# A change to a kernel

A Trainium2 kernel in raw Bass. Each change is traced through the code before it is run; then its result is given, and at the end why.

## The inputs

From the reference program:

~~~python
kernel_name = 'mk_seq_postln_d1_jaxref_r4_90f761'
_drawn_inputs = setup_inputs
def setup_inputs(seed: int=0):
    np.random.seed(seed)
    _w = jnp.asarray
    def _L0_attn_setup():
        import jax, jax.numpy as jnp
        import numpy as np
        NUM_HEADS = 16
        ATT_WINDOW = 128
        GLOBAL_SIZE = 64
        key = jax.random.key(seed)
        ks = jax.random.split(key, 10)
        B, S, HID = (1, 512, 256)
        w = lambda k: jax.random.normal(k, (HID, HID), jnp.float32) * 0.02
        b = lambda k: jax.random.normal(k, (HID,), jnp.float32) * 0.02
        return {'x': jax.random.normal(ks[0], (B, S, HID), jnp.float32), 'wq': w(ks[1]), 'bq': b(ks[2]), 'wk': w(ks[3]), 'bk': b(ks[4]), 'wv': w(ks[5]), 'bv': b(ks[6]), 'wo': w(ks[7]), 'bo': b(ks[8])}
    _L0_attn_in = _L0_attn_setup()
    def _L0_ffn_setup():
        import jax, jax.numpy as jnp
        import numpy as np
        B, T, D, E, H = (8, 512, 256, 8, 64)
        LN_EPS = 1e-05
        key = jax.random.key(seed)
        ks = jax.random.split(key, 4)
        return {'x': jax.random.normal(ks[0], (B, T, D), dtype=jnp.float32), 'Wg': jax.random.normal(ks[1], (E, D), dtype=jnp.float32) * 0.02, 'ln_scale': jnp.ones((E, D), dtype=jnp.float32), 'ln_bias': jnp.zeros((E, D), dtype=jnp.float32), 'W1': jax.random.normal(ks[2], (E, D, H), dtype=jnp.float32) * 0.02, 'b1': jnp.zeros((E, H), dtype=jnp.float32), 'W2': jax.random.normal(ks[3], (E, H, D), dtype=jnp.float32) * 0.02, 'b2': jnp.zeros((E, D), dtype=jnp.float32)}
    _L0_ffn_in = _L0_ffn_setup()
    _d = {'L0_attn_x': _L0_attn_in['x'], 'L0_attn_wq': _L0_attn_in['wq'], 'L0_attn_bq': _L0_attn_in['bq'], 'L0_attn_wk': _L0_attn_in['wk'], 'L0_attn_bk': _L0_attn_in['bk'], 'L0_attn_wv': _L0_attn_in['wv'], 'L0_attn_bv': _L0_attn_in['bv'], 'L0_attn_wo': _L0_attn_in['wo'], 'L0_attn_bo': _L0_attn_in['bo'], 'L0_ffn_Wg': _L0_ffn_in['Wg'], 'L0_ffn_ln_scale': _L0_ffn_in['ln_scale'], 'L0_ffn_ln_bias': _L0_ffn_in['ln_bias'], 'L0_ffn_W1': _L0_ffn_in['W1'], 'L0_ffn_b1': _L0_ffn_in['b1'], 'L0_ffn_W2': _L0_ffn_in['W2'], 'L0_ffn_b2': _L0_ffn_in['b2']}
    _x0 = _d['L0_attn_x']
    _d['L0_attn_x'] = jax.random.normal(jax.random.fold_in(jax.random.key(seed), 1), (2, 2048, 256), dtype=_x0.dtype)
    del _x0
    return _d
def setup_inputs(seed=0):
    import zlib
    import numpy as np
    out = dict(_drawn_inputs(seed))
    spreads = {'L0_ffn_ln_scale': (1.0, 0.6),
     'L0_ffn_ln_bias': (0.0, 2.0),
     'L0_ffn_b1': (0.0, 0.8),
     'L0_ffn_b2': (0.0, 0.1)}
    factors = {'L0_attn_wq': 8.0,
     'L0_attn_bq': 8.0,
     'L0_attn_wk': 8.0,
     'L0_attn_bk': 40.745,
     'L0_attn_wv': 8.0,
     'L0_attn_bv': 4.929,
     'L0_attn_wo': 5.678,
     'L0_attn_bo': 5.328}
    for name, (base, spread) in spreads.items():
        noise = np.random.default_rng([zlib.crc32(name.encode()), seed]).standard_normal(out[name].shape)
        drawn = base * np.exp(spread * noise) if base else spread * noise
        out[name] = jnp.asarray(drawn.astype(out[name].dtype))
    for name, factor in factors.items():
        out[name] = (out[name] * factor).astype(out[name].dtype)
    return out
~~~

## The kernel

This version passes the check below. Parts that the changes do not touch are left out, as marked.

~~~python
import concourse.bass as bass
from concourse import mybir
from contextlib import ExitStack
def windowed_attention_then_top1_experts(
    nc: bass.Bass,
    x_dram: bass.AP,
    wq_dram: bass.AP,
    bq_dram: bass.AP,
    wk_dram: bass.AP,
    bk_dram: bass.AP,
    wv_dram: bass.AP,
    bv_dram: bass.AP,
    wo_dram: bass.AP,
    bo_dram: bass.AP,
    wg_dram: bass.AP,
    ln_scale_dram: bass.AP,
    ln_bias_dram: bass.AP,
    w1_dram: bass.AP,
    b1_dram: bass.AP,
    w2_dram: bass.AP,
    b2_dram: bass.AP,
    out_dram: bass.AP,
):
    fp32 = mybir.dt.float32
    bf16 = mybir.dt.bfloat16
    i32 = mybir.dt.int32
    ALU = mybir.AluOpType
    ACT = mybir.ActivationFunctionType
    AX = mybir.AxisListType
    P = 128
    B, S, HID = x_dram.shape
    HEADS = 16
    DH = HID // HEADS
    WINDOW = 128
    GLOBALS = 64
    STRIDE = S // GLOBALS
    GPW = WINDOW // STRIDE
    NW = B * S // WINDOW
    WPB = S // WINDOW
    KC = HID // P
    UNITS = 4
    HPU = HEADS // UNITS
    VP = 32
    VA = DH + 1
    NV = HEADS * VA
    EXW = NV + HEADS
    SCALE = float(DH) ** -0.5
    CUT = -1.0e30
    EXPERTS, _, EH = w1_dram.shape
    FC = EXPERTS * EH // P
    EPC = P // EH
    EPS = 1e-5
    TG = 4
    NG = NW // TG
    NVEC = 3 * EXPERTS + 3
    GT = TG * P
    RSQRT_SEED = float(0x5F3759DF)
    NEWTON = 3
    NEWTON_STEPS = 2 + 4 * NEWTON
    ctx = ExitStack()
    with ctx:
        def sb(name, shape, dt=fp32):
            return ctx.enter_context(nc.sbuf_tensor(name, shape, dt))
        def sem(name):
            return ctx.enter_context(nc.semaphore(name))
        rows = sb("rows", [P, NW * HID])
# ... lines 67 to 73 left out
        ident_b = sb("ident_b", [P, P], bf16)
# ... lines 75 to 119 left out
        residual = sb("residual_t", [P, 2, HID])
        bn6 = sb("bn6", [P, TG, 6])
        mean_var = sb("mean_var", [P, 2, 2])
        stats = sb("stats_t", [P, NW * 2])
        rs1 = sb("rs1", [P, NW])
        var1 = sb("var1", [P, NW])
        rs2 = sb("rs2", [P, NW])
        nt = sb("newton_t", [P, NW])
        ny = sb("newton_y", [P, NW])
        nx = sb("newton_x", [P, NW])
# ... lines 130 to 134 left out
        w1s = sb("w1s", [P, KC, EXPERTS * EH])
# ... lines 136 to 144 left out
        rank = sb("rank", [P, EXPERTS])
        rank_i = sb("rank_i", [P, EXPERTS], i32)
        xh = pg[:, 0:2, :].rearrange("p u (t n) -> p (u t) n", t=TG // 2)
        xhT = xsum[:, 0, :].rearrange("p (b c n) -> p b c n", b=2, c=KC)
        zmax = sb("zmax", [P, 2, TG])
        hit = sb("hit", [P, TG, EXPERTS])
        onehot = sb("onehot", [P, TG, 3, EXPERTS], bf16)
        ohT = sb("ohT", [3 * EXPERTS, 2, GT], bf16)
        hT = xsum[:, 1, :].rearrange("p (f n) -> p f n", f=FC)
        hm = table[:, 0:4096].rearrange("p (b f n) -> p b f n", b=2, f=FC)
        ysum = table[:, 4096:6144].rearrange("p (b t n) -> p b t n", b=2, t=TG)
        ystat = sb("ystat", [P, 2, TG, 2])
        yrs = sb("yrs", [P, 3, TG])
        yout = table[:, 6144:8192].rearrange("p (b t n) -> p b t n", b=2, t=TG)
        scratch = nc.dram_tensor("global_sums", (P, EXW), fp32, kind="Internal").ap()
        ps = ctx.enter_context(nc.psum_tensor("ps", [P, 8, 512], fp32))
        ps_score = [ps[:, 0, :], ps[:, 1, :]]
        ps_dT = [ps[:, 2, :], ps[:, 3, :]]
# ... lines 163 to 166 left out
        def quad(u):
            return slice(32 * u, 32 * u + 32)
# ... lines 169 to 178 left out
        def row(ap, w, width):
            return ap[:, bass.ds(w * width, width)]
        def need(eng, s, count):
            if not isinstance(count, int) or count > 0:
                eng.wait_ge(s, count)
# ... lines 184 to 250 left out
        residual_ready = sem("residual_ready")
        bn_ready = sem("bn_ready")
        stats_ready = sem("stats_ready")
        moments_ready = sem("moments_ready")
        kept = [sem("kept0"), sem("kept1")]
        ln_step = sem("ln_step")
        xh_ready = sem("xh_ready")
        x1_ready = sem("x1_ready")
        xhT_in_psum = sem("xhT_in_psum")
        xhT_ready = sem("xhT_ready")
        z_in_psum = sem("z_in_psum")
        route_step = sem("route_step")
        onehot_ready = sem("onehot_ready")
        ohT_in_psum = sem("ohT_in_psum")
        ohT_ready = sem("ohT_ready")
        h_in_psum = sem("h_in_psum")
        mask_in_psum = sem("mask_in_psum")
        h_ready = sem("h_ready")
        hm_ready = sem("hm_ready")
        y_in_psum = sem("y_in_psum")
        ysum_ready = sem("ysum_ready")
        ybn_ready = sem("ybn_ready")
        ystat_ready = sem("ystat_ready")
        y_newton = sem("y_newton")
        yout_ready = sem("yout_ready")
        stored = [sem("stored0"), sem("stored1")]
        WQ, WK, WV, WO = range(4)
        x_w = x_dram.rearrange("b (w p) d -> p (b w) d", p=P)
        block = ctx.enter_context(nc.Block())
        LOOP_A = (3, NW - 1)
        def attention_steps(eng, step):
            for t in range(-1, LOOP_A[0]):
                step(t, t % 2)
            with eng.Fori(LOOP_A[0], LOOP_A[1] - 1, 2) as t:
                for k in range(2):
                    step(t + k, (LOOP_A[0] + k) % 2, steady=True)
            for t in range(LOOP_A[1], NW + 2):
                step(t, t % 2)
        def live(w, steady):
            return steady or 0 <= w < NW
        LOOP_B = (2, NG - 2)
        def expert_steps(eng, step):
            for n in range(-1, LOOP_B[0]):
                step(n, n % 2)
            with eng.Fori(LOOP_B[0], LOOP_B[1] - 1, 2) as n:
                for k in range(2):
                    step(n + k, (LOOP_B[0] + k) % 2, steady=True)
            for n in range(LOOP_B[1], NG + 1):
                step(n, n % 2)
        def live_group(n, steady):
            return steady or 0 <= n < NG
        @block.sync
        def _(sp):
            sp.dma_start(xg[:], x_dram.rearrange("b (g s) d -> (b g) s d", s=STRIDE)[:, 0, :]).then_inc(ld_xg, 16)
            for i, w in enumerate((wq_dram, wk_dram, wv_dram, wo_dram)):
                sp.dma_start(w_raw[:, i, :, :], w.rearrange("(c p) n -> p c n", p=P)).then_inc(ld_w, 16)
            x_t = x_w
            rows_v = rows[:].rearrange("p (w d) -> p w d", d=HID)
            for i in range(8):
                k = NW // 8
                sp.dma_start(rows_v[:, i * k:(i + 1) * k, :], x_t[:, i * k:(i + 1) * k, :]).then_inc(ld_x[i], 16)
            for c in range(KC):
                sp.dma_start(w1[:, c, :, :], w1_dram[:, c * P:(c + 1) * P, :].rearrange("e p h -> p e h")).then_inc(ld_w1, 16)
            sp.dma_start(w2[:], w2_dram.rearrange("(c e) h d -> (e h) c d", e=EPC)).then_inc(ld_w2, 16)
            sp.wait_ge(g_rows_ready, 2)
            sp.dma_start(scratch, g_row[:]).then_inc(g_stored, 16)
            sp.wait_ge(g_stored, 16)
            sp.wait_ge(table_zero, 1)
            sp.dma_start(table[0:P:STRIDE, :].rearrange("a (w c) -> a w c", c=EXW),
                         scratch.rearrange("(w a) c -> a w c", a=GPW)).then_inc(table_ready, 16)
            def step(t, p, steady=False):
                if live(t + 1, steady):
                    need(sp, xT_in_psum, t)
                    sp.dma_start(xs[:, 1 - p, :], x_w[:, bass.ds(t + 1, 1), :]).then_inc(xs_ready[1 - p], 16)
                if live(t - 3, steady):
                    sp.wait_ge(residual_ready, t - 2)
                    sp.dma_start(row(rows, t - 3, HID), residual[:, 1 - p, :]).then_inc(kept[1 - p], 16)
            attention_steps(sp, step)
            sp.wait_ge(residual_ready, NW)
            sp.dma_start(row(rows, NW - 1, HID), residual[:, (NW - 1) % 2, :]).then_inc(kept[(NW - 1) % 2], 16)
            def step(n, p, steady=False):
                if live_group(n - 1, steady):
                    sp.wait_ge(yout_ready, n)
                    out_t = out_dram.rearrange("b (w p) d -> p (b w) d", p=P)
                    sp.dma_start(out_t[:, bass.ds((n - 1) * TG, TG), :], yout[:, 1 - p, :, :]).then_inc(stored[1 - p], 16)
            expert_steps(sp, step)
            for p in range(2):
                sp.wait_ge(stored[p], 16 * (NG // 2))
        @block.gpsimd
        def _(pool):
            pool.memset(ident[:], 0.0).then_inc(pool_const, 1)
            pool.memset(ident_b[:], 0.0).then_inc(pool_const, 1)
            pool.memset(pick[:], 0.0).then_inc(pool_const, 1)
            pool.wait_ge(pool_const, 3)
# ... lines 345 to 374 left out
            def step(t, p, steady=False):
                nxt, cur, prev, pp = (live(t + k, steady) for k in (1, 0, -1, -2))
                def cut(u):
                    pool.wait_ge(shifted_ready, 4 * t + u + 1)
                    part = shifted[:, u, :].rearrange("p (h j) -> p h j", j=P)[:, :, 0:P:STRIDE]
                    pool.tensor_tensor(part, part, cut_cols[:], ALU.add).then_inc(cut_ready, 1)
                if cur:
                    cut(0)
                if prev:
                    pool.wait_ge(rest_ready, t)
                    pool.wait_ge(e_ready, t)
                    e = e_val[:, 1 - p, :]
                    r = wide(rest[:, 1 - p, :])
                    pool.tensor_tensor(r, r, e[:, 0:HEADS].unsqueeze(2).broadcast_to([P, HEADS, VA]),
                                       ALU.mult).then_inc(rest_step, 1)
                    pool.tensor_tensor(wide(gl[:]), wide(table[:, bass.ds((t - 1) * EXW, NV)]),
                                       e[:, HEADS:2 * HEADS].unsqueeze(2).broadcast_to([P, HEADS, VA]),
                                       ALU.mult).then_inc(rest_step, 1)
                    pool.wait_ge(rest_step, 3 * t - 1)
                    pool.tensor_tensor(rest[:, 1 - p, :], rest[:, 1 - p, :], gl[:], ALU.add).then_inc(rest_step, 1)
                if cur:
                    cut(1)
                if cur:
                    cut(2)
                if pp:
                    need(pool, residual_ready, t - 3)
                    pool.tensor_tensor(biased[:, p, :], row(rows, t - 2, HID), out_bias[:], ALU.add).then_inc(biased_ready, 1)
                if cur:
                    cut(3)
                    need(pool, e_ready, t - 1)
                    pool.wait_ge(guard_ready, 4 * t + 4)
                    pool.tensor_tensor(e_arg[:, p, 0:HEADS], zeros16[:], guard[:, p, :], ALU.subtract)
                    pool.tensor_tensor(e_arg[:, p, HEADS:2 * HEADS], table[:, bass.ds(t * EXW + NV, HEADS)],
                                       guard[:, p, :], ALU.subtract).then_inc(e_arg_ready, 1)
                if prev:
                    need(pool, aT_in_psum, t - 2)
                    pool.wait_ge(rden_ready, t)
                    pool.tensor_tensor(attn[:, 1 - p, :].rearrange("p (h e) -> p h e", e=DH),
                                       wide(num[:, 1 - p, :])[:, :, 0:DH],
                                       rden[:, 1 - p, :].unsqueeze(2).broadcast_to([P, HEADS, DH]),
                                       ALU.mult).then_inc(attn_ready, 1)
            attention_steps(pool, step)
        @block.scalar
        def _(act):
            act.dma_start(bo_wide[:], bo_dram.rearrange("(a n) -> a n", a=1).broadcast_to([P, HID])).then_inc(ld_bo, 16)
            for i, src in enumerate((wg_dram, ln_scale_dram, ln_bias_dram)):
                act.dma_start(vec_rows[EXPERTS * i:EXPERTS * (i + 1), :], src).then_inc(ld_gate, 16)
# ... lines 422 to 451 left out
            def step(t, p, steady=False):
                nxt, cur, prev, pp = (live(t + k, steady) for k in (1, 0, -1, -2))
                def exp(w, u):
                    g = 4 * w + u
                    need(act, pv_in_psum, g - 3)
                    act.wait_ge(dT_in_psum, g + 1)
                    act.activation(probs[:, u, :], ps_dT[u % 2], ACT.Exp).then_inc(probs_ready, 1)
                if prev:
                    exp(t - 1, 2)
                    need(act, rest_step, 3 * (t - 2))
                    act.wait_ge(e_arg_ready, t)
                    act.activation(e_val[:, 1 - p, :], e_arg[:, 1 - p, :], ACT.Exp).then_inc(e_ready, 1)
                if nxt:
                    need(act, kv_in_psum, t)
                    act.wait_ge(xT_in_psum, t + 2)
                    copy(xT[:, 1 - p, :, :].rearrange("p c n -> p (c n)"), ps_xq[:, 0:HID]).then_inc(xT_ready, 1)
                if prev:
                    exp(t - 1, 3)
                if pp:
                    need(act, o_in_psum, t - 3)
                    act.wait_ge(aT_in_psum, t - 1)
                    copy(aT[:, p, :, :].rearrange("p c n -> p (c n)"), ps_rao[:, 0:HID]).then_inc(aT_ready, 1)
                if nxt:
                    need(act, scores_in_psum, 4 * t)
                    act.wait_ge(kv_in_psum, t + 2)
                    for c in range(KC):
                        last = act.activation(kT[:, 1 - p, c, :], ps_kv[:, c * P:(c + 1) * P], ACT.Identity,
                                              bias=bk_col[:, c:c + 1])
                    last.then_inc(k_ready, 1)
                if cur:
                    exp(t, 0)
                if prev:
                    need(act, sums_in_psum, t - 1)
                    act.wait_ge(pv_in_psum, 4 * t)
                    copy(pvT[:], ps_pv).then_inc(pvT_ready, 1)
                if nxt:
                    need(act, pv_in_psum, 4 * t)
                    copy(padded(va[:, 1 - p, :])[:, :, 0:DH],
                         ps_kv[:, HID:2 * HID].rearrange("p (h e) -> p h e", e=DH)).then_inc(v_ready, 1)
                if cur:
                    exp(t, 1)
            attention_steps(act, step)
            def step(n, p, steady=False):
                nxt, cur, prev = (live_group(n + k, steady) for k in (1, 0, -1))
                def evacuate(pair):
                    act.wait_ge(xhT_in_psum, 2 * (n + 1) + pair + 1)
                    need(act, h_in_psum, 4 * n)
                    act.activation(xhT[:, 1 - p, :, pair * 2 * P:(pair + 1) * 2 * P].rearrange("p c (t n) -> p t c n", t=2),
                                   ps[:, 6, :].rearrange("p (t c n) -> p t c n", t=2, c=KC), ACT.Copy).then_inc(xhT_ready, 1)
                for c in range(FC):
                    if nxt and c >= 2:
                        evacuate(c - 2)
                    if cur:
                        need(act, hm_ready, 4 * n + c - 3)
                        act.wait_ge(h_in_psum, 4 * n + c + 1)
                        act.activation(hT[:, c, :], ps[:, c % 2, :], ACT.Gelu, bias=b1s[:, c:c + 1]).then_inc(h_ready, 1)
                if nxt:
                    act.wait_ge(ohT_in_psum, n + 2)
                    act.activation(ohT[:, 1 - p, :], ps[0:3 * EXPERTS, 7, 64:64 + GT // 2].bitcast(bf16), ACT.Copy).then_inc(ohT_ready, 1)
            act.wait_ge(ffn_w_ready, 1)
            expert_steps(act, step)
        @block.vector
        def _(dve):
            count = [0]
            def link(ins):
                count[0] += 1
                ins.then_inc(dve_const, 1)
                dve.wait_ge(dve_const, count[0])
            dve.wait_ge(pool_const, 13)
# ... lines 521 to 602 left out
            def step(t, p, steady=False):
# ... lines 604 to 614 left out
                def shift(u):
                    need(dve, dT_in_psum, 4 * t + u - 3)
                    dve.wait_ge(guard_ready, 4 * t + u + 1)
                    dve.tensor_tensor(keys(shifted[:, u, :]), keys(ps_score[u % 2]),
                                      by_head(guard[:, p, :])[:, u].unsqueeze(3).broadcast_to([P, KC, 2, P]),
                                      ALU.subtract).then_inc(shifted_ready, 1)
                def queries(c):
                    dve.wait_ge(q_in_psum, t + 2)
                    return dve.scalar_tensor_tensor(qm[:, 1 - p, c, :, :],
                                                    ps_xq[:, HID + c * P:HID + (c + 1) * P].unsqueeze(1).broadcast_to([P, 2, P]),
                                                    bq_col[:, c:c + 1], q_scale[:], ALU.add, ALU.mult)
                if cur:
                    reduce(0)
                    need(dve, num_ready, t - 1)
                    dve.wait_ge(r_in_psum, t + 1)
                    dve.tensor_tensor(rest[:, p, :], ps_rao[:, 0:NV], v_all[:, bass.ds(t // WPB * NV, NV)],
                                      ALU.add).then_inc(rest_ready, 1)
                    bound(0)
                if cur:
# ... lines 634 to 674 left out
                if pp:
                    dve.bn_aggr(mean_var[:, p, :], bn6[:, 0, :]).then_inc(stats_ready, 1)
                if prev:
                    if pp:
                        dve.wait_ge(stats_ready, t - 1)
                    dve.wait_ge(num_ready, t)
                    dve.reciprocal(rden[:, 1 - p, :], wide(num[:, 1 - p, :])[:, :, DH]).then_inc(rden_ready, 1)
                elif pp:
                    dve.wait_ge(stats_ready, t - 1)
                if pp:
                    dve.tensor_copy(row(stats, t - 2, 2), mean_var[:, p, :]).then_inc(moments_ready, 1)
            attention_steps(dve, step)
            def rsqrt(x, y, t, signal, start):
                k = [0]
                def link(ins):
                    k[0] += 1
                    ins.then_inc(signal, 1)
                    dve.wait_ge(signal, start + k[0])
                link(dve.tensor_scalar(t.bitcast(i32), x.bitcast(i32), 1, None, ALU.logical_shift_right))
                link(dve.tensor_scalar(y.bitcast(i32), t.bitcast(i32), -1.0, RSQRT_SEED, ALU.mult, ALU.add))
                for _ in range(NEWTON):
                    link(dve.tensor_tensor(t, y, y, ALU.mult))
                    link(dve.tensor_tensor(t, t, x, ALU.mult))
                    link(dve.tensor_scalar(t, t, -0.5, 1.5, ALU.mult, ALU.add))
                    link(dve.tensor_tensor(y, y, t, ALU.mult))
                return start + k[0]
            dve.wait_ge(moments_ready, NW)
            for k in kept:
                dve.wait_ge(k, 16 * (NW // 2))
            var = stats[:].rearrange("p (w s) -> p w s", s=2)[:, :, 1]
            done = [0]
            def ln_link(ins):
                done[0] += 1
                ins.then_inc(ln_step, 1)
                dve.wait_ge(ln_step, done[0])
            ln_link(dve.tensor_scalar(nx[:], var, EPS, None, ALU.add))
            done[0] = rsqrt(nx[:], rs1[:], nt[:], ln_step, done[0])
            ln_link(dve.tensor_tensor(var1[:], rs1[:], rs1[:], ALU.mult))
            ln_link(dve.tensor_tensor(var1[:], var1[:], var, ALU.mult))
            ln_link(dve.tensor_scalar(var1[:], var1[:], EPS, None, ALU.add))
            done[0] = rsqrt(var1[:], rs2[:], nt[:], ln_step, done[0])
            ln_link(dve.tensor_tensor(rs2[:], rs1[:], rs2[:], ALU.mult))
            def step(n, p, steady=False):
                nxt, cur, prev = (live_group(n + k, steady) for k in (1, 0, -1))
                def normalise(j):
                    w = TG * (n + 1) + j
                    need(dve, xhT_in_psum, 2 * (n + 1) - 2 + j // 2 + 1)
                    dve.tensor_scalar(xh[:, j, :], row(rows, w, HID), stats[:, bass.ds(2 * w, 1)], rs2[:, bass.ds(w, 1)],
                                      ALU.subtract, ALU.mult).then_inc(xh_ready, 1)
                    dve.tensor_scalar(row(rows, w, HID), row(rows, w, HID), stats[:, bass.ds(2 * w, 1)], rs1[:, bass.ds(w, 1)],
                                      ALU.subtract, ALU.mult).then_inc(x1_ready, 1)
                def finish(j):
                    w = TG * (n - 1) + j
                    dve.wait_ge(y_in_psum, w + 1)
                    dve.wait_ge(x1_ready, w + 1)
                    dve.tensor_tensor(ysum[:, 1 - p, j, :], ps[:, 4 + j % 2, 0:HID], row(rows, w, HID), ALU.add).then_inc(ysum_ready, 1)
                    dve.wait_ge(ysum_ready, w + 1)
                    dve.bn_stats(bn6[:, j, :], ysum[:, 1 - p, j, :]).then_inc(ybn_ready, 1)
                for c in range(FC):
                    if nxt and c < 2:
                        normalise(2 * c)
                        normalise(2 * c + 1)
                    if cur:
                        dve.wait_ge(h_ready, 4 * n + c + 1)
                        dve.wait_ge(mask_in_psum, 4 * n + c + 1)
                        need(dve, y_in_psum, 4 * (n - 1))
                        dve.tensor_tensor(hm[:, p, c, :], ps[:, 2 + c % 2, :], hT[:, c, :], ALU.mult).then_inc(hm_ready, 1)
                    if nxt and c == FC - 1:
                        z = ps[:, 7, 0:TG * EXPERTS].rearrange("p (t e) -> p t e", e=EXPERTS)
                        r = 4 * (n + 1)
                        dve.wait_ge(z_in_psum, n + 2)
                        dve.tensor_reduce(zmax[:, 0, :], z, op=ALU.max, axis=AX.X).then_inc(route_step, 1)
                        dve.wait_ge(route_step, r + 1)
                        dve.tensor_tensor(hit[:], z, zmax[:, 0, :].unsqueeze(2).broadcast_to([P, TG, EXPERTS]), ALU.is_equal).then_inc(route_step, 1)
                        dve.wait_ge(route_step, r + 2)
                        dve.tensor_tensor(hit[:], hit[:], rank[:].unsqueeze(1).broadcast_to([P, TG, EXPERTS]), ALU.mult).then_inc(route_step, 1)
                        dve.wait_ge(route_step, r + 3)
                        dve.tensor_reduce(zmax[:, 1, :], hit[:], op=ALU.max, axis=AX.X).then_inc(route_step, 1)
                        dve.wait_ge(route_step, r + 4)
                        dve.tensor_tensor(onehot[:], hit[:].unsqueeze(2).broadcast_to([P, TG, 3, EXPERTS]),
                                          zmax[:, 1, :].unsqueeze(2).unsqueeze(2).broadcast_to([P, TG, 3, EXPERTS]),
                                          ALU.is_equal).then_inc(onehot_ready, 1)
                    if prev:
                        finish(c)
                if prev:
                    dve.wait_ge(ybn_ready, 4 * n)
                    dve.memset(yrs[:, 0, :], EPS)
                    for j in range(TG):
                        last = dve.bn_aggr(ystat[:, 1 - p, j, :], bn6[:, j, :])
                    last.then_inc(ystat_ready, 1)
                    k = (n - 1) * (NEWTON_STEPS + 1)
                    dve.wait_ge(ystat_ready, n)
                    dve.tensor_tensor(yrs[:, 0, :], ystat[:, 1 - p, :, 1], yrs[:, 0, :], ALU.add).then_inc(y_newton, 1)
                    dve.wait_ge(y_newton, k + 1)
                    rsqrt(yrs[:, 0, :], yrs[:, 1, :], yrs[:, 2, :], y_newton, k + 1)
                    need(dve, stored[1 - p], 16 * ((n - 1) // 2))
                    for j in range(TG):
                        last = dve.tensor_scalar(yout[:, 1 - p, j, :], ysum[:, 1 - p, j, :], ystat[:, 1 - p, j, 0:1],
                                                 yrs[:, 1, j:j + 1], ALU.subtract, ALU.mult)
                    last.then_inc(yout_ready, 1)
            expert_steps(dve, step)
        @block.tensor
        def _(pe):
            mm = nc.tensor.matmul
            def product(out, lhsT, rhs):
                for c in range(KC):
                    last = mm(out, lhsT(c), rhs(c), start=(c == 0), stop=(c == KC - 1))
                return last
# ... lines 783 to 928 left out
            pe.wait_ge(ffn_w_ready, 1)
            pe.wait_ge(residual_ready, NW)
            pe.wait_ge(ld_w2, 16)
            def step(n, p, steady=False):
                nxt, cur, prev = (live_group(n + k, steady) for k in (1, 0, -1))
                for c in range(FC):
                    if cur:
                        if c == 0:
                            pe.wait_ge(xhT_ready, 2 * n + 2)
                            pe.wait_ge(ohT_ready, n + 1)
                        need(pe, hm_ready, 4 * n + c - 1)
                        mm(ps[:, 2 + c % 2, :], pick[:, c, :], ohT[:, p, :], start=True, stop=True).then_inc(mask_in_psum, 1)
                        need(pe, h_ready, 4 * n + c - 1)
                        product(ps[:, c % 2, :], lambda k: w1s[:, k, c * P:(c + 1) * P], lambda k: xhT[:, p, k, :]).then_inc(h_in_psum, 1)
                    if nxt and c < 2:
                        g = 2 * (n + 1) + c
                        need(pe, xhT_ready, g)
                        pe.wait_ge(xh_ready, 2 * g + 2)
                        for j in range(2):
                            for k in range(KC):
                                last = nc.tensor.transpose(ps[:, 6, (j * KC + k) * P:(j * KC + k + 1) * P],
                                                           xh[:, 2 * c + j, k * P:(k + 1) * P], ident[:])
                        last.then_inc(xhT_in_psum, 1)
                    if nxt and c == 2:
                        pe.wait_ge(xhT_ready, 2 * n + 4)
                        need(pe, ohT_ready, n + 1)
                        for j in range(TG):
                            last = product(ps[:, 7, j * EXPERTS:(j + 1) * EXPERTS],
                                           lambda k: xhT[:, 1 - p, k, j * P:(j + 1) * P], lambda k: vecT[:, k, 0:EXPERTS])
                        last.then_inc(z_in_psum, 1)
                    if prev:
                        w = TG * (n - 1) + c
# ... lines 961 to 964 left out
                        for f in range(FC):
                            mm(y, hm[:, 1 - p, f, c * P:(c + 1) * P], w2[:, f, :], start=(f == 0), stop=False)
                        mm(y, ohT[:, 1 - p, c * P:(c + 1) * P], b2_stack[:], start=False, stop=True).then_inc(y_in_psum, 1)
                if nxt:
                    pe.wait_ge(onehot_ready, n + 2)
                    for j in range(TG):
                        last = nc.tensor.transpose(ps[0:3 * EXPERTS, 7, 64 + j * P // 2:64 + (j + 1) * P // 2].bitcast(bf16),
                                                   onehot[:, j, :, :].rearrange("p r e -> p (r e)"), ident_b[:])
                    last.then_inc(ohT_in_psum, 1)
            expert_steps(pe, step)
_INS = ['L0_attn_x', 'L0_attn_wq', 'L0_attn_bq', 'L0_attn_wk', 'L0_attn_bk', 'L0_attn_wv', 'L0_attn_bv',
        'L0_attn_wo', 'L0_attn_bo', 'L0_ffn_Wg', 'L0_ffn_ln_scale', 'L0_ffn_ln_bias', 'L0_ffn_W1', 'L0_ffn_b1',
        'L0_ffn_W2', 'L0_ffn_b2']
_OUTS = [((2, 2048, 256), 'float32')]
def kernel(**inputs):
# ... lines 980 to 985 left out
    for name in _INS:
        a = _np.ascontiguousarray(inputs[name])
        arrays[f"in_{name}_dram"] = a
        args.append(nc.dram_tensor(f"in_{name}_dram", a.shape, _mybir.dt.from_np(a.dtype), kind="ExternalInput").ap())
    for i, (shape, dtype) in enumerate(_OUTS):
        dt = _mybir.dt.from_np(_np.dtype(dtype))
        args.append(nc.dram_tensor(f"out_{i}_dram", shape, dt, kind="ExternalOutput").ap())
# ... lines 993 to 997 left out
~~~

## The check

Each version is built for the chip and then run in the instruction-level simulator with its race detector on. The run must end, and the outputs must be finite and agree with the reference within bounds. A version can fail by a data race, a semaphore race, a deadlock, NaN or inf, wrong values, a read of memory that it has not written, or a refusal by the build. The simulator fills memory that was never written with NaN and refuses most reads of bytes that still belong to an earlier tile.

## Change 1, to the kernel above

~~~diff
--- before.py
+++ after.py
@@ -154,8 +154,10 @@
         hm = table[:, 0:4096].rearrange("p (b f n) -> p b f n", b=2, f=FC)
         ysum = table[:, 4096:6144].rearrange("p (b t n) -> p b t n", b=2, t=TG)
         ystat = sb("ystat", [P, 2, TG, 2])
-        yrs = sb("yrs", [P, 3, TG])
+        yrs = sb("yrs", [P, 2, TG])
         yout = table[:, 6144:8192].rearrange("p (b t n) -> p b t n", b=2, t=TG)
+        yvar = sb("yvar", [P, TG])
+        ytmp = sb("ytmp", [P, TG])
         scratch = nc.dram_tensor("global_sums", (P, EXW), fp32, kind="Internal").ap()
         ps = ctx.enter_context(nc.psum_tensor("ps", [P, 8, 512], fp32))
         ps_score = [ps[:, 0, :], ps[:, 1, :]]
@@ -252,10 +254,11 @@
         bn_ready = sem("bn_ready")
         stats_ready = sem("stats_ready")
         moments_ready = sem("moments_ready")
+        centred = sem("centred")
         kept = [sem("kept0"), sem("kept1")]
         ln_step = sem("ln_step")
+        ln_ready = sem("ln_ready")
         xh_ready = sem("xh_ready")
-        x1_ready = sem("x1_ready")
         xhT_in_psum = sem("xhT_in_psum")
         xhT_ready = sem("xhT_ready")
         z_in_psum = sem("z_in_psum")
@@ -272,12 +275,15 @@
         ybn_ready = sem("ybn_ready")
         ystat_ready = sem("ystat_ready")
         y_newton = sem("y_newton")
+        yrs_ready = sem("yrs_ready")
+        y_centred = sem("y_centred")
         yout_ready = sem("yout_ready")
         stored = [sem("stored0"), sem("stored1")]
         WQ, WK, WV, WO = range(4)
         x_w = x_dram.rearrange("b (w p) d -> p (b w) d", p=P)
         block = ctx.enter_context(nc.Block())
         LOOP_A = (3, NW - 1)
+        EARLY = NW - TG
         def attention_steps(eng, step):
             for t in range(-1, LOOP_A[0]):
                 step(t, t % 2)
@@ -295,7 +301,7 @@
             with eng.Fori(LOOP_B[0], LOOP_B[1] - 1, 2) as n:
                 for k in range(2):
                     step(n + k, (LOOP_B[0] + k) % 2, steady=True)
-            for n in range(LOOP_B[1], NG + 1):
+            for n in range(LOOP_B[1], NG + 2):
                 step(n, n % 2)
         def live_group(n, steady):
             return steady or 0 <= n < NG
@@ -323,16 +329,16 @@
                     need(sp, xT_in_psum, t)
                     sp.dma_start(xs[:, 1 - p, :], x_w[:, bass.ds(t + 1, 1), :]).then_inc(xs_ready[1 - p], 16)
                 if live(t - 3, steady):
-                    sp.wait_ge(residual_ready, t - 2)
+                    sp.wait_ge(centred, t - 2)
                     sp.dma_start(row(rows, t - 3, HID), residual[:, 1 - p, :]).then_inc(kept[1 - p], 16)
             attention_steps(sp, step)
-            sp.wait_ge(residual_ready, NW)
+            sp.wait_ge(centred, NW)
             sp.dma_start(row(rows, NW - 1, HID), residual[:, (NW - 1) % 2, :]).then_inc(kept[(NW - 1) % 2], 16)
             def step(n, p, steady=False):
-                if live_group(n - 1, steady):
-                    sp.wait_ge(yout_ready, n)
+                if live_group(n - 2, steady):
+                    sp.wait_ge(yout_ready, n - 1)
                     out_t = out_dram.rearrange("b (w p) d -> p (b w) d", p=P)
-                    sp.dma_start(out_t[:, bass.ds((n - 1) * TG, TG), :], yout[:, 1 - p, :, :]).then_inc(stored[1 - p], 16)
+                    sp.dma_start(out_t[:, bass.ds((n - 2) * TG, TG), :], yout[:, p, :, :]).then_inc(stored[p], 16)
             expert_steps(sp, step)
             for p in range(2):
                 sp.wait_ge(stored[p], 16 * (NG // 2))
@@ -399,6 +405,10 @@
                 if pp:
                     need(pool, residual_ready, t - 3)
                     pool.tensor_tensor(biased[:, p, :], row(rows, t - 2, HID), out_bias[:], ALU.add).then_inc(biased_ready, 1)
+                if live(t - 3, steady):
+                    pool.wait_ge(stats_ready, t - 2)
+                    pool.tensor_tensor(residual[:, 1 - p, :], residual[:, 1 - p, :],
+                                       mean_var[:, 1 - p, 0:1].broadcast_to([P, HID]), ALU.subtract).then_inc(centred, 1)
                 if cur:
                     cut(3)
                     need(pool, e_ready, t - 1)
@@ -414,6 +424,24 @@
                                        rden[:, 1 - p, :].unsqueeze(2).broadcast_to([P, HEADS, DH]),
                                        ALU.mult).then_inc(attn_ready, 1)
             attention_steps(pool, step)
+            pool.wait_ge(stats_ready, NW)
+            last = (NW - 1) % 2
+            pool.tensor_tensor(residual[:, last, :], residual[:, last, :],
+                               mean_var[:, last, 0:1].broadcast_to([P, HID]), ALU.subtract).then_inc(centred, 1)
+            def normalise(m, p):
+                part = ysum[:, p, :, :]
+                need(pool, stored[p], 16 * (m // 2))
+                pool.wait_ge(ystat_ready, m + 1)
+                pool.tensor_tensor(yout[:, p, :, :], part, ystat[:, p, :, 0:1].broadcast_to([P, TG, HID]),
+                                   ALU.subtract).then_inc(y_centred, 1)
+                pool.wait_ge(y_centred, m + 1)
+                pool.wait_ge(yrs_ready, m + 1)
+                pool.tensor_tensor(yout[:, p, :, :], yout[:, p, :, :],
+                                   yrs[:, p, :].unsqueeze(2).broadcast_to([P, TG, HID]), ALU.mult).then_inc(yout_ready, 1)
+            def step(n, p, steady=False):
+                if live_group(n - 2, steady):
+                    normalise(n - 2, p)
+            expert_steps(pool, step)
         @block.scalar
         def _(act):
             act.dma_start(bo_wide[:], bo_dram.rearrange("(a n) -> a n", a=1).broadcast_to([P, HID])).then_inc(ld_bo, 16)
@@ -491,24 +519,40 @@
                 if cur:
                     exp(t, 1)
             attention_steps(act, step)
+            def scale_rows(n, pair):
+                for j in (2 * pair, 2 * pair + 1):
+                    w = TG * n + j
+                    act.activation(xh[:, j, :], row(rows, w, HID), ACT.Copy, scale=rs2[:, bass.ds(w, 1)]).then_inc(xh_ready, 1)
             def step(n, p, steady=False):
                 nxt, cur, prev = (live_group(n + k, steady) for k in (1, 0, -1))
                 def evacuate(pair):
+                    need(act, h_in_psum, 4 * n)
                     act.wait_ge(xhT_in_psum, 2 * (n + 1) + pair + 1)
-                    need(act, h_in_psum, 4 * n)
                     act.activation(xhT[:, 1 - p, :, pair * 2 * P:(pair + 1) * 2 * P].rearrange("p c (t n) -> p t c n", t=2),
                                    ps[:, 6, :].rearrange("p (t c n) -> p t c n", t=2, c=KC), ACT.Copy).then_inc(xhT_ready, 1)
+                    if live_group(n + 2, steady):
+                        scale_rows(n + 2, pair)
                 for c in range(FC):
-                    if nxt and c >= 2:
-                        evacuate(c - 2)
                     if cur:
                         need(act, hm_ready, 4 * n + c - 3)
                         act.wait_ge(h_in_psum, 4 * n + c + 1)
                         act.activation(hT[:, c, :], ps[:, c % 2, :], ACT.Gelu, bias=b1s[:, c:c + 1]).then_inc(h_ready, 1)
+                    if nxt and c < 2:
+                        evacuate(c)
                 if nxt:
+                    need(act, y_in_psum, 4 * n)
                     act.wait_ge(ohT_in_psum, n + 2)
                     act.activation(ohT[:, 1 - p, :], ps[0:3 * EXPERTS, 7, 64:64 + GT // 2].bitcast(bf16), ACT.Copy).then_inc(ohT_ready, 1)
+                if not steady and n == 0:
+                    for k in kept:
+                        act.wait_ge(k, 16 * (NW // 2))
+                    act.wait_ge(ln_ready, 2)
             act.wait_ge(ffn_w_ready, 1)
+            for k in kept:
+                act.wait_ge(k, 16 * (EARLY // 2))
+            act.wait_ge(ln_ready, 1)
+            for pair in range(2):
+                scale_rows(0, pair)
             expert_steps(act, step)
         @block.vector
         def _(dve):
@@ -623,6 +667,8 @@
                     return dve.scalar_tensor_tensor(qm[:, 1 - p, c, :, :],
                                                     ps_xq[:, HID + c * P:HID + (c + 1) * P].unsqueeze(1).broadcast_to([P, 2, P]),
                                                     bq_col[:, c:c + 1], q_scale[:], ALU.add, ALU.mult)
+                if not steady and t == NW:
+                    factors(0, EARLY)
                 if cur:
                     reduce(0)
                     need(dve, num_ready, t - 1)
@@ -683,7 +729,6 @@
                     dve.wait_ge(stats_ready, t - 1)
                 if pp:
                     dve.tensor_copy(row(stats, t - 2, 2), mean_var[:, p, :]).then_inc(moments_ready, 1)
-            attention_steps(dve, step)
             def rsqrt(x, y, t, signal, start):
                 k = [0]
                 def link(ins):
@@ -698,80 +743,104 @@
                     link(dve.tensor_scalar(t, t, -0.5, 1.5, ALU.mult, ALU.add))
                     link(dve.tensor_tensor(y, y, t, ALU.mult))
                 return start + k[0]
-            dve.wait_ge(moments_ready, NW)
+            ln_done = [0]
+            def factors(first, end):
+                part = slice(first, end)
+                var = stats[:].rearrange("p (w s) -> p w s", s=2)[:, part, 1]
+                def ln_link(ins):
+                    ln_done[0] += 1
+                    ins.then_inc(ln_step, 1)
+                    dve.wait_ge(ln_step, ln_done[0])
+                dve.wait_ge(moments_ready, end)
+                ln_link(dve.tensor_scalar(nx[:, part], var, EPS, None, ALU.add))
+                ln_done[0] = rsqrt(nx[:, part], rs1[:, part], nt[:, part], ln_step, ln_done[0])
+                ln_link(dve.tensor_tensor(var1[:, part], rs1[:, part], rs1[:, part], ALU.mult))
+                ln_link(dve.tensor_tensor(var1[:, part], var1[:, part], var, ALU.mult))
+                ln_link(dve.tensor_scalar(var1[:, part], var1[:, part], EPS, None, ALU.add))
+                ln_done[0] = rsqrt(var1[:, part], rs2[:, part], nt[:, part], ln_step, ln_done[0])
+                dve.tensor_tensor(rs2[:, part], rs1[:, part], rs2[:, part], ALU.mult).then_inc(ln_ready, 1)
+            attention_steps(dve, step)
+            factors(EARLY, NW)
             for k in kept:
                 dve.wait_ge(k, 16 * (NW // 2))
-            var = stats[:].rearrange("p (w s) -> p w s", s=2)[:, :, 1]
-            done = [0]
-            def ln_link(ins):
-                done[0] += 1
-                ins.then_inc(ln_step, 1)
-                dve.wait_ge(ln_step, done[0])
-            ln_link(dve.tensor_scalar(nx[:], var, EPS, None, ALU.add))
-            done[0] = rsqrt(nx[:], rs1[:], nt[:], ln_step, done[0])
-            ln_link(dve.tensor_tensor(var1[:], rs1[:], rs1[:], ALU.mult))
-            ln_link(dve.tensor_tensor(var1[:], var1[:], var, ALU.mult))
-            ln_link(dve.tensor_scalar(var1[:], var1[:], EPS, None, ALU.add))
-            done[0] = rsqrt(var1[:], rs2[:], nt[:], ln_step, done[0])
-            ln_link(dve.tensor_tensor(rs2[:], rs1[:], rs2[:], ALU.mult))
             def step(n, p, steady=False):
-                nxt, cur, prev = (live_group(n + k, steady) for k in (1, 0, -1))
-                def normalise(j):
-                    w = TG * (n + 1) + j
-                    need(dve, xhT_in_psum, 2 * (n + 1) - 2 + j // 2 + 1)
-                    dve.tensor_scalar(xh[:, j, :], row(rows, w, HID), stats[:, bass.ds(2 * w, 1)], rs2[:, bass.ds(w, 1)],
-                                      ALU.subtract, ALU.mult).then_inc(xh_ready, 1)
-                    dve.tensor_scalar(row(rows, w, HID), row(rows, w, HID), stats[:, bass.ds(2 * w, 1)], rs1[:, bass.ds(w, 1)],
-                                      ALU.subtract, ALU.mult).then_inc(x1_ready, 1)
+                nxt, cur, prev, pp = (live_group(n + k, steady) for k in (1, 0, -1, -2))
+                y = yrs[:, p, :]
+                def newton(k):
+                    at = NEWTON_STEPS * (n - 2)
+                    if k == 0:
+                        dve.wait_ge(ystat_ready, n - 1)
+                        last = dve.tensor_scalar(yvar[:], ystat[:, p, :, 1], EPS, None, ALU.add)
+                    else:
+                        dve.wait_ge(y_newton, at + k)
+                    if k == 1:
+                        last = dve.tensor_scalar(ytmp[:].bitcast(i32), yvar[:].bitcast(i32), 1, None, ALU.logical_shift_right)
+                    if k == 2:
+                        if not steady:
+                            need(dve, yout_ready, n - 3)
+                        last = dve.tensor_scalar(y.bitcast(i32), ytmp[:].bitcast(i32), -1.0, RSQRT_SEED, ALU.mult, ALU.add)
+                    if k >= 3:
+                        i = (k - 3) % 4
+                        if i == 0:
+                            last = dve.tensor_tensor(ytmp[:], y, y, ALU.mult)
+                        if i == 1:
+                            last = dve.tensor_tensor(ytmp[:], ytmp[:], yvar[:], ALU.mult)
+                        if i == 2:
+                            last = dve.tensor_scalar(ytmp[:], ytmp[:], -0.5, 1.5, ALU.mult, ALU.add)
+                        if i == 3:
+                            last = dve.tensor_tensor(y, y, ytmp[:], ALU.mult)
+                    last.then_inc(yrs_ready if k == NEWTON_STEPS else y_newton, 1)
+                def newtons(first, end):
+                    if pp:
+                        for k in range(first, end):
+                            newton(k)
                 def finish(j):
                     w = TG * (n - 1) + j
+                    if j == 0:
+                        need(dve, y_centred, n - 2)
                     dve.wait_ge(y_in_psum, w + 1)
-                    dve.wait_ge(x1_ready, w + 1)
-                    dve.tensor_tensor(ysum[:, 1 - p, j, :], ps[:, 4 + j % 2, 0:HID], row(rows, w, HID), ALU.add).then_inc(ysum_ready, 1)
+                    dve.scalar_tensor_tensor(ysum[:, 1 - p, j, :], row(rows, w, HID), rs1[:, bass.ds(w, 1)],
+                                             ps[:, 4 + j % 2, 0:HID], ALU.mult, ALU.add).then_inc(ysum_ready, 1)
+                    newtons(4 * j, min(4 * j + 2, NEWTON_STEPS + 1))
                     dve.wait_ge(ysum_ready, w + 1)
                     dve.bn_stats(bn6[:, j, :], ysum[:, 1 - p, j, :]).then_inc(ybn_ready, 1)
+                z = ps[:, 7, 0:TG * EXPERTS].rearrange("p (t e) -> p t e", e=EXPERTS)
+                def route(k):
+                    dve.wait_ge(z_in_psum, n + 2) if k == 0 else dve.wait_ge(route_step, 4 * (n + 1) + k)
+                    if k == 0:
+                        dve.tensor_reduce(zmax[:, 0, :], z, op=ALU.max, axis=AX.X).then_inc(route_step, 1)
+                    if k == 1:
+                        dve.tensor_tensor(hit[:], z, zmax[:, 0, :].unsqueeze(2).broadcast_to([P, TG, EXPERTS]),
+                                          ALU.is_equal).then_inc(route_step, 1)
+                    if k == 2:
+                        dve.tensor_tensor(hit[:], hit[:], rank[:].unsqueeze(1).broadcast_to([P, TG, EXPERTS]),
+                                          ALU.mult).then_inc(route_step, 1)
+                    if k == 3:
+                        dve.tensor_reduce(zmax[:, 1, :], hit[:], op=ALU.max, axis=AX.X).then_inc(route_step, 1)
+                    if k == 4:
+                        dve.tensor_tensor(onehot[:], hit[:].unsqueeze(2).broadcast_to([P, TG, 3, EXPERTS]),
+                                          zmax[:, 1, :].unsqueeze(2).unsqueeze(2).broadcast_to([P, TG, 3, EXPERTS]),
+                                          ALU.is_equal).then_inc(onehot_ready, 1)
                 for c in range(FC):
-                    if nxt and c < 2:
-                        normalise(2 * c)
-                        normalise(2 * c + 1)
                     if cur:
                         dve.wait_ge(h_ready, 4 * n + c + 1)
                         dve.wait_ge(mask_in_psum, 4 * n + c + 1)
                         need(dve, y_in_psum, 4 * (n - 1))
                         dve.tensor_tensor(hm[:, p, c, :], ps[:, 2 + c % 2, :], hT[:, c, :], ALU.mult).then_inc(hm_ready, 1)
-                    if nxt and c == FC - 1:
-                        z = ps[:, 7, 0:TG * EXPERTS].rearrange("p (t e) -> p t e", e=EXPERTS)
-                        r = 4 * (n + 1)
-                        dve.wait_ge(z_in_psum, n + 2)
-                        dve.tensor_reduce(zmax[:, 0, :], z, op=ALU.max, axis=AX.X).then_inc(route_step, 1)
-                        dve.wait_ge(route_step, r + 1)
-                        dve.tensor_tensor(hit[:], z, zmax[:, 0, :].unsqueeze(2).broadcast_to([P, TG, EXPERTS]), ALU.is_equal).then_inc(route_step, 1)
-                        dve.wait_ge(route_step, r + 2)
-                        dve.tensor_tensor(hit[:], hit[:], rank[:].unsqueeze(1).broadcast_to([P, TG, EXPERTS]), ALU.mult).then_inc(route_step, 1)
-                        dve.wait_ge(route_step, r + 3)
-                        dve.tensor_reduce(zmax[:, 1, :], hit[:], op=ALU.max, axis=AX.X).then_inc(route_step, 1)
-                        dve.wait_ge(route_step, r + 4)
-                        dve.tensor_tensor(onehot[:], hit[:].unsqueeze(2).broadcast_to([P, TG, 3, EXPERTS]),
-                                          zmax[:, 1, :].unsqueeze(2).unsqueeze(2).broadcast_to([P, TG, 3, EXPERTS]),
-                                          ALU.is_equal).then_inc(onehot_ready, 1)
+                    if nxt and c == 2:
+                        for k in range(5):
+                            route(k)
                     if prev:
                         finish(c)
-                if prev:
-                    dve.wait_ge(ybn_ready, 4 * n)
-                    dve.memset(yrs[:, 0, :], EPS)
+                    elif pp:
+                        newtons(4 * c, min(4 * c + 2, NEWTON_STEPS + 1))
+                    if prev and c == FC - 1:
+                        dve.wait_ge(ybn_ready, 4 * n)
+                    newtons(4 * c + 2, min(4 * c + 4, NEWTON_STEPS + 1))
+                if prev:
                     for j in range(TG):
                         last = dve.bn_aggr(ystat[:, 1 - p, j, :], bn6[:, j, :])
                     last.then_inc(ystat_ready, 1)
-                    k = (n - 1) * (NEWTON_STEPS + 1)
-                    dve.wait_ge(ystat_ready, n)
-                    dve.tensor_tensor(yrs[:, 0, :], ystat[:, 1 - p, :, 1], yrs[:, 0, :], ALU.add).then_inc(y_newton, 1)
-                    dve.wait_ge(y_newton, k + 1)
-                    rsqrt(yrs[:, 0, :], yrs[:, 1, :], yrs[:, 2, :], y_newton, k + 1)
-                    need(dve, stored[1 - p], 16 * ((n - 1) // 2))
-                    for j in range(TG):
-                        last = dve.tensor_scalar(yout[:, 1 - p, j, :], ysum[:, 1 - p, j, :], ystat[:, 1 - p, j, 0:1],
-                                                 yrs[:, 1, j:j + 1], ALU.subtract, ALU.mult)
-                    last.then_inc(yout_ready, 1)
             expert_steps(dve, step)
         @block.tensor
         def _(pe):
@@ -935,11 +1004,12 @@
                     if cur:
                         if c == 0:
                             pe.wait_ge(xhT_ready, 2 * n + 2)
+                        need(pe, h_ready, 4 * n + c - 1)
+                        product(ps[:, c % 2, :], lambda k: w1s[:, k, c * P:(c + 1) * P], lambda k: xhT[:, p, k, :]).then_inc(h_in_psum, 1)
+                        if c == 0:
                             pe.wait_ge(ohT_ready, n + 1)
                         need(pe, hm_ready, 4 * n + c - 1)
                         mm(ps[:, 2 + c % 2, :], pick[:, c, :], ohT[:, p, :], start=True, stop=True).then_inc(mask_in_psum, 1)
-                        need(pe, h_ready, 4 * n + c - 1)
-                        product(ps[:, c % 2, :], lambda k: w1s[:, k, c * P:(c + 1) * P], lambda k: xhT[:, p, k, :]).then_inc(h_in_psum, 1)
                     if nxt and c < 2:
                         g = 2 * (n + 1) + c
                         need(pe, xhT_ready, g)
@@ -949,6 +1019,12 @@
                                 last = nc.tensor.transpose(ps[:, 6, (j * KC + k) * P:(j * KC + k + 1) * P],
                                                            xh[:, 2 * c + j, k * P:(k + 1) * P], ident[:])
                         last.then_inc(xhT_in_psum, 1)
+                    if nxt and c == 3:
+                        pe.wait_ge(onehot_ready, n + 2)
+                        for j in range(TG):
+                            last = nc.tensor.transpose(ps[0:3 * EXPERTS, 7, 64 + j * P // 2:64 + (j + 1) * P // 2].bitcast(bf16),
+                                                       onehot[:, j, :, :].rearrange("p r e -> p (r e)"), ident_b[:])
+                        last.then_inc(ohT_in_psum, 1)
                     if nxt and c == 2:
                         pe.wait_ge(xhT_ready, 2 * n + 4)
                         need(pe, ohT_ready, n + 1)
@@ -965,12 +1041,6 @@
                         for f in range(FC):
                             mm(y, hm[:, 1 - p, f, c * P:(c + 1) * P], w2[:, f, :], start=(f == 0), stop=False)
                         mm(y, ohT[:, 1 - p, c * P:(c + 1) * P], b2_stack[:], start=False, stop=True).then_inc(y_in_psum, 1)
-                if nxt:
-                    pe.wait_ge(onehot_ready, n + 2)
-                    for j in range(TG):
-                        last = nc.tensor.transpose(ps[0:3 * EXPERTS, 7, 64 + j * P // 2:64 + (j + 1) * P // 2].bitcast(bf16),
-                                                   onehot[:, j, :, :].rearrange("p r e -> p (r e)"), ident_b[:])
-                    last.then_inc(ohT_in_psum, 1)
             expert_steps(pe, step)
 _INS = ['L0_attn_x', 'L0_attn_wq', 'L0_attn_bq', 'L0_attn_wk', 'L0_attn_bk', 'L0_attn_wv', 'L0_attn_bv',
         'L0_attn_wo', 'L0_attn_bo', 'L0_ffn_Wg', 'L0_ffn_ln_scale', 'L0_ffn_ln_bias', 'L0_ffn_W1', 'L0_ffn_b1',
~~~

### Trace

1. Hunks in order.
- Buffers: `yrs` becomes [P, 2, TG]; `yvar` and `ytmp` are new, [P, TG].
- Semaphores: `centred`, `ln_ready`, `yrs_ready`, `y_centred` in, `x1_ready` out. `EARLY = NW - TG` = 28. The expert loop gains trip n = 9.
- SP: the `rows` write-back waits `centred`; the output store moves to group n-2, buffer p.
- Pool: subtracts the mean in `residual`; later centres and scales into `yout`.
- ACT: `scale_rows` writes `xh`; evacuations move to c = 0, 1; a `y_in_psum` wait precedes the ohT copy.
- DVE: `factors` runs in two parts; Newton is spread over the step; `finish` uses `rs1`; routing sits at c = 2.
- PE: h product before mask; onehot transposes move from step end to c = 3, before the y of c = 3.

2. Sizes: NW = 32, NG = 8. Attention trips are -1..2, 3..30, 31..33; expert trips are -1..1, 2..5, 6..9. SBUF grows by a few small tiles.

3. Attention centring. At step t Pool handles window t-3, parity 1-p, after `stats_ready` t-2. DVE raises it once per window, so windows 0..t-3 are aggregated and `bn_stats` has finished reading `residual`. SP then waits `centred` t-2 and stores. Trip 3 handles window 0, trip 33 window 30; the tails on Pool and SP handle window 31. All 32 are covered.

4. Can DVE overwrite `mean_var[:, 1-p]` or `residual[:, 1-p]` (window t-1, step t+1) while Pool still works on window t-3? The residual write is in the left-out part of step. The write-back DMA read that buffer in the passing kernel too, and `kept` is split by parity for that reuse; a wait there puts the DMA, hence `centred`, hence Pool's read, before the new window. No printed line contradicts it.

5. Does Pool's new wait make a cycle? Before it comes cut(2), which waits `shifted_ready` 4t+3, so DVE is already in step t and past the aggregation of step t-1. At t = 32 it needs 30 aggregations (DVE step 31), at t = 33 it needs 31, the tail 32. DVE step 33 needs the biased row of window 31, which Pool issues before the centring of trip 33. SP's load of window t+1 now stands behind centring at Pool step t-1, which depends on scores of window t-1, an earlier window. No cycle is visible.

6. `factors(0, 28)` at t = 32 waits `moments_ready` 28; 30 have been raised. Both function names exist before `attention_steps(dve, step)` runs. Counts carry on in `ln_done`. The slices 0:28 and 28:32 are disjoint. The final product raises `ln_ready`. `rs1` was finished under `ln_step` waits.

7. ACT reads `rows` and `rs2`. Groups 0..6 use windows 0..27; ACT first waits 16*14 on each `kept` and `ln_ready` 1. Could increments for window 28 fill in for window 26? The DMA of 28 comes after the residual of 28, which per step 4 follows the kept of 26. Group 7 is scaled at n = 5, after the full waits closing trip 0. `ACT.Copy` with a [P, 1] scale: the Trainium skill says an ACTIVATE takes scale as an immediate or a per-partition pointer.

8. `xh` hazards. `scale_rows(n+2, pair)` follows `evacuate(pair)`, which waited `xhT_in_psum` 2(n+1)+pair+1, so PE has read those rows of group n+1. PE waits `xh_ready` 2g+2: at n = -1 values 2 and 4, both raised by the initial calls; at n = 0 values 6 and 8, raised in trip -1. `xh` lies over `pg`, whose users are left out; the printed attention code of ACT and Pool does not name it. PE's bank writes still stand behind `residual_ready` NW, and the last DVE work after that signal is on SBUF statistics.

9. PE and ACT, step n. Bank 6: pair 1 waits `xhT_ready` 2(n+1)+1, which ACT raises after Gelu 0. z at c = 2 waits 2n+4, raised after Gelu 1. DVE routes at c = 2 after hm; PE c = 3 needs `h_ready` 4n+2 and `hm_ready` 4n+2, both earlier, then `onehot_ready` n+2. DVE needs no PE c = 3 work for routing, so no cycle.

10. Bank 7 and `ohT`. Transposes start after onehot, so the DVE reads of z are over. The next z waits for ACT's copy through `ohT_ready`. The transposes no longer follow all y products, so could ACT overwrite `ohT[:, 1-p]` while y of group n-1 reads it? `need(act, y_in_psum, 4 * n)` covers all four y of that step. PE's y at c = 3 has no visible need of ACT's copy.

11. `finish`: `rows` is centred, so rows*rs1 + y equals the old sum; the operand order matches `queries`, and one input is PSUM. `ysum[:, 1-p]` last held group n-3; `y_centred` n-2 covers that and the `ystat` reuse.

12. Newton: k = 0..13 raise `y_newton`, 14 per group, matching `at` = 14(n-2); k = 14 raises `yrs_ready`. Slots: c = 0 runs 0..3, c = 3 runs 12, 13, 14. At n = 9 the `elif pp` branch keeps the first pairs. The iteration k = 3..14 is three rounds of four. The next k = 0 waits on `ystat_ready`, raised by an aggregation issued after k = 14.

13. `yrs[:, p]` reuse: the wait on `yout_ready` n-3 is skipped when steady. What else orders Pool's multiply for group n-4? In steady trips `finish(0)` has waited `y_centred` n-2, raised by the subtract of group n-3, which Pool issues after that multiply. The Trainium skill says each Q7 core starts the next instruction after its own share of the previous one, and completion needs all eight, so the multiply is complete. At n = 9 there is no `finish`, and the explicit wait of 6 applies.

14. Pool tail: group m waits `stored[p]` 16*(m//2), 0 for m = 0, 1 and 48 for m = 7, then `ystat_ready` m+1. The in-place multiply waits `y_centred` m+1 and `yrs_ready` m+1. SP stores at n = m+2 after `yout_ready` m+1; each parity ends at 64. The `table` alias is free, since DVE entered expert work after all `kept`, which follow all Pool attention.

15. Weighing: no fault found. Riskiest is the steady reuse of `yrs[:, p]`, closed by `need(dve, y_centred, n - 2)` with Pool's order. The left-out `kept` wait and `pg` users leave some doubt. The forecast is a pass.

Verdict before the run: it passes the check (chance of passing: 83 in 100).

### Result

The version passed the check.

## Why change 1 passed

A near version failed with a data race:

~~~text
RaceCondition: Single-core race (core 0)
WRITE(ohT) without proper synchronization with prior op READ(ohT) which is PE instruction #2409, but this WRITE is only synchronized with PE instructions through #2404.
Prior Instruction I-3328 :  PE Matmult out=[dt.float32@ps_set+2560:[[4096, 128], [1, 256]]] in=[dt.bfloat16@b2_stack_set:[[256, 24], [1, 256]], dt.bfloat16@ohT_set+384:[[1024, 24], [1, 128]]] start_tensor_calc=False stop_tensor_calc=True tile_size=(32, 128) tile_position=(0, 0)  update:S[y_in_psum]++1
[cut]
~~~

From that version to this one:

~~~diff
--- before.py
+++ after.py
@@ -541,5 +541,5 @@
                         evacuate(c)
                 if nxt:
-                    need(act, mask_in_psum, 4 * n)
+                    need(act, y_in_psum, 4 * n)
                     act.wait_ge(ohT_in_psum, n + 2)
                     act.activation(ohT[:, 1 - p, :], ps[0:3 * EXPERTS, 7, 64:64 + GT // 2].bitcast(bf16), ACT.Copy).then_inc(ohT_ready, 1)
@@ -1005,9 +1005,10 @@
                         if c == 0:
                             pe.wait_ge(xhT_ready, 2 * n + 2)
+                        need(pe, h_ready, 4 * n + c - 1)
+                        product(ps[:, c % 2, :], lambda k: w1s[:, k, c * P:(c + 1) * P], lambda k: xhT[:, p, k, :]).then_inc(h_in_psum, 1)
+                        if c == 0:
                             pe.wait_ge(ohT_ready, n + 1)
                         need(pe, hm_ready, 4 * n + c - 1)
                         mm(ps[:, 2 + c % 2, :], pick[:, c, :], ohT[:, p, :], start=True, stop=True).then_inc(mask_in_psum, 1)
-                        need(pe, h_ready, 4 * n + c - 1)
-                        product(ps[:, c % 2, :], lambda k: w1s[:, k, c * P:(c + 1) * P], lambda k: xhT[:, p, k, :]).then_inc(h_in_psum, 1)
                     if nxt and c < 2:
                         g = 2 * (n + 1) + c
~~~

The change moves the onehot transposes into PE's c = 3 slot, ahead of the last y product of the step. Before, they stood at step end, so `act.wait_ge(ohT_in_psum, n + 2)` also told ACT that all four y products of group n-1 had been issued earlier on PE and were done. After the move that count says nothing about the c = 3 product, whose last matmul reads `ohT[:, 1 - p, ...]`, the half that ACT's copy then overwrites.

The line that keeps it right is `need(act, y_in_psum, 4 * n)`. Group n-1 brings `y_in_psum` to 4(n-1)+4 = 4n, so the wait covers the c = 3 read.

The near version waited `mask_in_psum` 4n there, which counts masks of groups up to n-1, all multiplied a step earlier. Its message says the write of `ohT` is ordered through PE #2404 only, while the reader is #2409, a matmul with `b2_stack` and `ohT_set+384` (columns 384 to 511 of the half at offset 0, hence c = 3) that raises `y_in_psum`.

The deciding rule, that a write by another engine must wait for a count raised at or after the last read, is what the message enforces.

On a chip. No chip run of this version is shown, and a pass in the simulator leaves that open.

The trace in hindsight. Step 10 decided it: it asked whether ACT could overwrite `ohT[:, 1-p]` and closed it with the `y_in_psum` line, count 4n, and checked that PE's y does not wait on the copy.

Step 11 is incomplete, not wrong in its outcome, in "`y_centred` n-2 covers that and the `ystat` reuse". Count n-2 means groups 0..n-3 centred, which covers Pool's reads; but DVE's own Newton read of `ystat` column 1 for group n-3 is covered by the `y_newton` waits instead.

Steps 4 and 8 rested on left-out lines (the `kept` wait in the attention step, the users of `pg`); the pass settles both for the simulator only.

To carry over. When a signalling instruction is moved ahead of other work on its engine, list the reads its count used to cover, and check that each consumer that overwrites those operands now waits on a count raised at or after the last read.
